# A change to a kernel

A Trainium2 kernel in Tile for eight cores. Each change is traced through the code before it is run; then its result is given, and at the end why.

## The inputs

From the reference program:

~~~python
kernel_name = 'mk_seq_preln_d1_jaxref_r4_71f852'
_drawn_inputs = setup_float32
def setup_float32(seed: int=0):
    np.random.seed(seed)
    _w = jnp.asarray
    def _L0_attn_setup():
        import jax, jax.numpy as jnp
        import numpy as np
        D_MODEL = 256
        N_HEADS = 16
        D_K = D_MODEL // N_HEADS
        SEQ = 1024
        BATCH = 2
        LOCAL_WINDOW = 128
        SCALE = 1.0 / float(np.sqrt(D_K))
        INIT = 1.0 / float(np.sqrt(D_MODEL))
        def _local_mask(seq_len: int) -> jnp.ndarray:
            i = jnp.arange(seq_len)[:, None]
            j = jnp.arange(seq_len)[None, :]
            return (j <= i) & (j >= i - LOCAL_WINDOW)
        key = jax.random.key(0)
        ks = jax.random.split(key, 9)
        mk = lambda k: jax.random.normal(k, (D_MODEL, D_MODEL), dtype=jnp.float32) * INIT
        return {'x': jax.random.normal(ks[0], (BATCH, SEQ, D_MODEL), dtype=jnp.float32), 'Wq': mk(ks[1]), 'bq': jnp.zeros((D_MODEL,), jnp.float32), 'Wk': mk(ks[2]), 'bk': jnp.zeros((D_MODEL,), jnp.float32), 'Wv': mk(ks[3]), 'bv': jnp.zeros((D_MODEL,), jnp.float32), 'Wo': mk(ks[4]), 'bo': jnp.zeros((D_MODEL,), jnp.float32)}
    _L0_attn_in = _L0_attn_setup()
    def _L0_ffn_setup():
        import jax, jax.numpy as jnp
        import numpy as np
        key = jax.random.key(0)
        kx, kw = jax.random.split(key)
        x = jax.random.normal(kx, (32, 1024, 256), dtype=jnp.float32)
        weight = jax.random.normal(kw, (256, 256), dtype=jnp.float32) * 0.01
        return {'x': x, 'weight': weight}
    _L0_ffn_in = _L0_ffn_setup()
    _d = {'L0_attn_x': _L0_attn_in['x'], 'L0_attn_Wq': _L0_attn_in['Wq'], 'L0_attn_bq': _L0_attn_in['bq'], 'L0_attn_Wk': _L0_attn_in['Wk'], 'L0_attn_bk': _L0_attn_in['bk'], 'L0_attn_Wv': _L0_attn_in['Wv'], 'L0_attn_bv': _L0_attn_in['bv'], 'L0_attn_Wo': _L0_attn_in['Wo'], 'L0_attn_bo': _L0_attn_in['bo'], 'L0_ffn_weight': _L0_ffn_in['weight']}
    _x0 = _d['L0_attn_x']
    _d['L0_attn_x'] = jax.random.normal(jax.random.fold_in(jax.random.key(0), 1), (8, 1024, 256), dtype=_x0.dtype)
    del _x0
    return _d
def setup_float32(seed=0):
    import zlib
    import numpy as np
    out = dict(_drawn_inputs(seed))
    spreads = {'L0_attn_bq': (0.0, 0.539),
     'L0_attn_bk': (0.0, 0.8),
     'L0_attn_bv': (0.0, 0.1),
     'L0_attn_bo': (0.0, 0.1)}
    factors = {}
    for name, (base, spread) in spreads.items():
        noise = np.random.default_rng([zlib.crc32(name.encode()), seed]).standard_normal(out[name].shape)
        drawn = base * np.exp(spread * noise) if base else spread * noise
        out[name] = jnp.asarray(drawn.astype(out[name].dtype))
    for name, factor in factors.items():
        out[name] = (out[name] * factor).astype(out[name].dtype)
    return out
def setup_inputs():
    return {k: jnp.asarray(v).astype(jnp.bfloat16) for k, v in setup_float32(0).items()}
~~~

## The kernel

This version passes the check below.

~~~python
from concourse import mybir, bass
import concourse.tile as tile
F32 = mybir.dt.float32
BF16 = mybir.dt.bfloat16
ALU = mybir.AluOpType
ACTF = mybir.ActivationFunctionType
AX = mybir.AxisListType
PS = bass.MemoryType.PSUM
S = 1024
D = 256
H = 16
NT = 8
EPS_LN = 1e-5
EPS_ATT = 1e-9
SCALE = 0.25
def input_shard_spec():
    return {"L0_attn_x": (("core_a", "core_b", "hbm"), None, None)}
def kernel(tc, ins, outs):
    nc = tc.nc
    x = ins["L0_attn_x"]
    out = outs[0]
    pid = nc.sync.partition_id()
    with (
        tc.sbuf_pool(name="const", bufs=1) as cp,
        tc.sbuf_pool(name="work", bufs=3) as wp,
        tc.tile_pool(name="ps_s", bufs=2, space=PS) as ps_s,
        tc.tile_pool(name="ps_c", bufs=1, space=PS) as ps_c,
        tc.tile_pool(name="ps_m", bufs=3, space=PS) as ps_m,
    ):
        x_sb = cp.tile([128, NT, D], BF16, name="x_sb")
        xr = x[0].rearrange("(t p) d -> p t d", p=128)
        w_sb = {}
        for n in ("q", "k", "v", "o"):
            w_sb[n] = cp.tile([128, 2, D], BF16, name=f"w{n}_sb")
        w_sb["f"] = cp.tile([128, 2, D], BF16, name="wf_sb")
        wsrc = {"q": "L0_attn_Wq", "k": "L0_attn_Wk", "v": "L0_attn_Wv", "o": "L0_attn_Wo", "f": "L0_ffn_weight"}
        def loadw(eng, n):
            eng.dma_start(out=w_sb[n][:], in_=ins[wsrc[n]].rearrange("(c p) i -> p c i", p=128))
        nc.sync.dma_start(out=x_sb[:, 0:2], in_=xr[:, 0:2])
        loadw(nc.scalar, "q")
        nc.sync.dma_start(out=x_sb[:, 2:4], in_=xr[:, 2:4])
        loadw(nc.scalar, "k")
        nc.sync.dma_start(out=x_sb[:, 4:8], in_=xr[:, 4:8])
        loadw(nc.scalar, "v")
        bq = cp.tile([128, 2], BF16, name="bq")
        bk = cp.tile([128, 2], BF16, name="bk")
        bv = cp.tile([128, 2], BF16, name="bv")
        bo = cp.tile([1, D], BF16, name="bo")
        with nc.allow_non_contiguous_dma(reason="bias columns"):
            nc.sync.dma_start(out=bq[:], in_=ins["L0_attn_bq"].rearrange("(c p) -> p c", p=128))
            nc.sync.dma_start(out=bk[:], in_=ins["L0_attn_bk"].rearrange("(c p) -> p c", p=128))
            nc.sync.dma_start(out=bv[:], in_=ins["L0_attn_bv"].rearrange("(c p) -> p c", p=128))
        nc.sync.dma_start(out=bo[:], in_=ins["L0_attn_bo"].rearrange("(o d) -> o d", o=1))
        loadw(nc.scalar, "o")
        loadw(nc.scalar, "f")
        ident = cp.tile([128, 128], BF16, name="ident")
        nc.gpsimd.memset(ident[:], 1.0)
        nc.gpsimd.affine_select(out=ident[:], in_=ident[:], pattern=[[-1, 128]], compare_op=ALU.is_equal,
                                fill=0.0, base=0, channel_multiplier=1)
        tri = cp.tile([128, 128], BF16, name="tri")
        nc.gpsimd.memset(tri[:], 1.0)
        nc.gpsimd.affine_select(out=tri[:], in_=tri[:], pattern=[[1, 128]], compare_op=ALU.is_ge,
                                fill=0.0, base=0, channel_multiplier=-1)
        mhalf = cp.tile([128, NT], F32, name="mhalf")
        nc.gpsimd.memset(mhalf[:], -0.5)
        ones_r = cp.tile([1, 128], BF16, name="ones_r")
        nc.gpsimd.memset(ones_r[:], 1.0)
        ones_c = cp.tile([128, 1], BF16, name="ones_c")
        nc.gpsimd.memset(ones_c[:], 1.0)
        hm = cp.tile([128, 2], F32, name="hm")
        hmi = cp.tile([128, 8, 16], F32, name="hmi")
        hrow = cp.tile([128, 8, 16], BF16, name="hrow")
        nc.gpsimd.memset(hrow[:], 0.0)
        nc.gpsimd.memset(hrow[:, 0:8:2], 1.0)
        bqf = cp.tile([128, 2], F32, name="bqf")
        bkf = cp.tile([128, 2], F32, name="bkf")
        nc.vector.tensor_copy(bqf[:], bq[:])
        nc.vector.tensor_copy(bkf[:], bk[:])
        pt = ps_m.tile([128, 512], F32, name="pm", tag="pm")
        nc.tensor.matmul(pt[:, 0:1], hrow[0:1].rearrange("p a b -> p (a b)"), ones_r[0:1, 0:1], start=True, stop=True)
        nc.vector.tensor_copy(hm[:, 0:1], pt[:, 0:1])
        nc.vector.tensor_scalar(out=hm[:, 1:2], in0=hm[:, 0:1], scalar1=-1.0, scalar2=1.0, op0=ALU.mult, op1=ALU.add)
        wT = {}
        wf_s = cp.tile([128, 2, D], BF16, name="wf_s")
        wf_n = cp.tile([128, 2, D], BF16, name="wf_n")
        nc.gpsimd.tensor_scalar(out=wf_s[:], in0=w_sb["f"][:], scalar1=0.0, scalar2=None, op0=ALU.is_gt)
        nc.gpsimd.tensor_scalar(out=wf_n[:], in0=w_sb["f"][:], scalar1=0.0, scalar2=None, op0=ALU.is_lt)
        nc.gpsimd.tensor_tensor(out=wf_s[:], in0=wf_s[:], in1=wf_n[:], op=ALU.subtract)
        w_src = dict(w_sb)
        w_src["f"] = wf_s
        def make_wT(n):
            t = cp.tile([128, 2, D], BF16, name=f"w{n}T")
            p = ps_m.tile([128, 2, D], BF16, name="pmb", tag="pm")
            for ic in range(2):
                for oc in range(2):
                    nc.tensor.transpose(p[:, ic, oc * 128:(oc + 1) * 128],
                                        w_src[n][:, oc, ic * 128:(ic + 1) * 128], ident[:])
            nc.scalar.copy(out=t[:], in_=p[:])
            wT[n] = t
        xn = cp.tile([128, NT, D], BF16, name="xn")
        xnT = cp.tile([128, 2, S], BF16, name="xnT")
        st = cp.tile([128, NT, 6], F32, name="st1")
        mv = cp.tile([128, NT, 2], F32, name="mv1")
        rs = cp.tile([128, NT], F32, name="rs1")
        def layer_norm(src, dst, t0, n, st, mv, rs):
            for t in range(t0, t0 + n):
                nc.vector.bn_stats(out=st[:, t], in_=src(t))
                nc.vector.bn_aggr(out=mv[:, t], in_=st[:, t])
            tmp = wp.tile([128, n], F32, name="lntmp", tag="lntmp")
            nc.vector.tensor_scalar(out=tmp[:], in0=mv[:, t0:t0 + n, 1], scalar1=EPS_LN, scalar2=None, op0=ALU.add)
            nc.gpsimd.tensor_tensor(out=rs[:, t0:t0 + n], in0=tmp[:], in1=mhalf[:, 0:n], op=ALU.pow)
            for t in range(t0, t0 + n):
                nc.vector.tensor_scalar(out=dst(t), in0=src(t), scalar1=mv[:, t, 0:1], scalar2=rs[:, t:t + 1],
                                        op0=ALU.subtract, op1=ALU.mult)
        qT = cp.tile([128, 2, S], BF16, name="qT")
        kTe = cp.tile([128, 2, S], BF16, name="kTe")
        kTo = cp.tile([128, 2, S], BF16, name="kTo")
        v17 = cp.tile([128, NT, H, 17], BF16, name="v17")
        nc.gpsimd.memset(v17[:, :, :, 16:17], 1.0)
        sx = cp.tile([128, 2], BF16, name="sx")
        for g in range(4):
            layer_norm(lambda t: x_sb[:, t], lambda t: xn[:, t], 2 * g, 2, st, mv, rs)
            p = ps_m.tile([128, 2, D], BF16, name="pmb", tag="pm")
            for t in (2 * g, 2 * g + 1):
                for ic in range(2):
                    nc.tensor.transpose(p[:, ic, (t - 2 * g) * 128:(t - 2 * g + 1) * 128],
                                        xn[:, t, ic * 128:(ic + 1) * 128], ident[:])
            nc.scalar.copy(out=xnT[:, :, g * 256:(g + 1) * 256], in_=p[:])
            if g == 0:
                make_wT("q")
                make_wT("k")
                make_wT("v")
        for hb in range(2):
            cs = slice(hb * 512, hb * 512 + 512)
            for oc in range(2):
                p = ps_m.tile([128, 512], F32, name="pm", tag="pm")
                for ic in range(2):
                    nc.tensor.matmul(p[:], wT["q"][:, ic, oc * 128:(oc + 1) * 128], xnT[:, ic, cs],
                                     start=ic == 0, stop=ic == 1)
                nc.vector.tensor_scalar(out=qT[:, oc, cs], in0=p[:], scalar1=bqf[:, oc:oc + 1], scalar2=None, op0=ALU.add)
                p = ps_m.tile([128, 512], F32, name="pm", tag="pm")
                for ic in range(2):
                    nc.tensor.matmul(p[:], wT["k"][:, ic, oc * 128:(oc + 1) * 128], xnT[:, ic, cs],
                                     start=ic == 0, stop=ic == 1)
                nc.vector.tensor_scalar(out=kTe[:, oc, cs], in0=p[:], scalar1=bkf[:, oc:oc + 1], scalar2=hm[:, 0:1],
                                        op0=ALU.add, op1=ALU.mult)
                nc.vector.tensor_scalar(out=kTo[:, oc, cs], in0=p[:], scalar1=bkf[:, oc:oc + 1], scalar2=hm[:, 1:2],
                                        op0=ALU.add, op1=ALU.mult)
            for t in range(4 * hb, 4 * hb + 4):
                p = ps_m.tile([128, 256], F32, name="pm", tag="pm")
                for ic in range(2):
                    nc.tensor.matmul(p[:], xnT[:, ic, t * 128:(t + 1) * 128], wT["v"][:, ic, :],
                                     start=ic == 0, stop=ic == 1)
                nc.vector.tensor_copy(v17[:, t, :, 0:16], p[:].rearrange("p (h d) -> p h d", h=H))
        make_wT("o")
        make_wT("f")
        p = ps_m.tile([128, 512], F32, name="pm", tag="pm")
        for ic in range(2):
            for t in range(NT):
                nc.tensor.matmul(p[:, ic:ic + 1], xn[:, t, ic * 128:(ic + 1) * 128], ones_c[:],
                                 start=t == 0, stop=t == NT - 1)
        nc.vector.tensor_copy(sx[:], p[:, 0:2])
        p = ps_m.tile([128, 512], F32, name="pm", tag="pm")
        for oc in range(2):
            for ic in range(2):
                nc.tensor.matmul(p[:, oc:oc + 1], wT["v"][:, ic, oc * 128:(oc + 1) * 128], sx[:, ic:ic + 1],
                                 start=ic == 0, stop=ic == 1)
        sv = cp.tile([128, 2], BF16, name="sv")
        svf = cp.tile([128, 2], F32, name="svf")
        nc.vector.scalar_tensor_tensor(out=svf[:], in0=bv[:], scalar=float(S), in1=p[:, 0:2], op0=ALU.mult, op1=ALU.add)
        nc.vector.tensor_scalar(out=sv[:], in0=svf[:], scalar1=EPS_ATT, scalar2=None, op0=ALU.mult)
        p = ps_m.tile([128, 512], F32, name="pm", tag="pm")
        for i, (col, c) in enumerate([(bv, 0), (bv, 1), (sv, 0), (sv, 1)]):
            nc.tensor.matmul(p[0:1, 0:D], col[:, c:c + 1], wT["o"][:, c, :], start=i == 0, stop=i == 3)
        brow = cp.tile([1, D], F32, name="brow")
        nc.vector.tensor_tensor(out=brow[:], in0=p[0:1, 0:D], in1=bo[:], op=ALU.add)
        brow_h = cp.tile([1, D], BF16, name="brow_h")
        brow_l = cp.tile([1, D], BF16, name="brow_l")
        nc.vector.tensor_copy(brow_h[:], brow[:])
        nc.vector.tensor_tensor(out=brow_l[:], in0=brow[:], in1=brow_h[:], op=ALU.subtract)
        pb = ps_m.tile([128, 512], F32, name="pm", tag="pm")
        nc.tensor.matmul(pb[:, 0:D], ones_r[:], brow_h[:], start=True, stop=False)
        nc.tensor.matmul(pb[:, 0:D], ones_r[:], brow_l[:], start=False, stop=True)
        bias_bc = cp.tile([128, D], F32, name="bias_bc")
        nc.vector.tensor_copy(bias_bc[:], pb[:, 0:D])
        xres = cp.tile([128, NT, D], F32, name="xres")
        for t in range(NT):
            nc.gpsimd.tensor_tensor(out=xres[:, t], in0=x_sb[:, t], in1=bias_bc[:], op=ALU.add)
        rden = cp.tile([128, NT, H], F32, name="rden")
        y = cp.tile([128, NT, D], F32, name="y")
        zn = cp.tile([128, NT, D], BF16, name="zn")
        st2 = cp.tile([128, NT, 6], F32, name="st2")
        mv2 = cp.tile([128, NT, 2], F32, name="mv2")
        rs2 = cp.tile([128, NT], F32, name="rs2")
        ob = cp.tile([128, NT, D], BF16, name="ob")
        every = cp.tile([128, 8, NT, D], BF16, name="every")
        def attention(j):
            pc = ps_c.tile([128, H, 17], F32, name="pc", tag="pc")
            qs = slice(j * 128, j * 128 + 128)
            kts = [j - 1, j] if j else [j]
            nk = len(kts)
            first = True
            for o in range(2):
                for rp in range(2):
                    sc = ps_s.tile([128, 2, 2, 2, 128], F32, name="sc", tag="sc")
                    for ri in range(2):
                        r = 2 * rp + ri
                        for e in range(2):
                            kT = kTe if e == 0 else kTo
                            for ki, kt in enumerate(kts):
                                nc.tensor.matmul(sc[:, ri, e, ki], kT[32 * r:32 * r + 32, o, kt * 128:(kt + 1) * 128],
                                                 qT[32 * r:32 * r + 32, o, qs], start=True, stop=True)
                    pr = wp.tile([128, 2, 2, 2, 128], BF16, name="pr", tag="pr")
                    for_ap = lambda t: (t[:].rearrange("p r e k q -> p (r e) k q")[:, :, 0:nk])
                    nc.scalar.activation(out=for_ap(pr), in_=for_ap(sc), func=ACTF.Exp, scale=SCALE)
                    cur = pr[:].rearrange("p r e k q -> p (r e) k q")[:, :, nk - 1]
                    nc.vector.tensor_tensor(out=cur, in0=cur, in1=tri[:].unsqueeze(1).broadcast_to([128, 4, 128]),
                                            op=ALU.mult)
                    if j:
                        prv = pr[:].rearrange("p r e k q -> p (r e) k q")[:, :, 0]
                        nc.gpsimd.affine_select(out=prv, in_=prv, pattern=[[0, 4], [-1, 128]], compare_op=ALU.is_ge,
                                                fill=0.0, base=0, channel_multiplier=1)
                    for ri in range(2):
                        for e in range(2):
                            h = o * 8 + (2 * rp + ri) * 2 + e
                            for ki, kt in enumerate(kts):
                                nc.tensor.matmul(pc[:, h], pr[:, ri, e, ki], v17[:, kt, h],
                                                 start=first, stop=ki == nk - 1, skip_group_check=True)
                                first = False
            nc.vector.reciprocal(out=rden[:, j], in_=pc[:, :, 16])
            cn = wp.tile([128, H, 16], BF16, name="cn", tag="cn")
            nc.vector.tensor_tensor(out=cn[:], in0=pc[:, :, 0:16],
                                    in1=rden[:, j].unsqueeze(2).broadcast_to([128, H, 16]), op=ALU.mult)
            p = ps_m.tile([128, 2, 128], BF16, name="pmb", tag="pm")
            cnf = cn[:].rearrange("p h d -> p (h d)")
            for ic in range(2):
                nc.tensor.transpose(p[:, ic], cnf[:, ic * 128:(ic + 1) * 128], ident[:])
            cT = wp.tile([128, 2, 128], BF16, name="cT", tag="cT")
            nc.vector.tensor_copy(cT[:], p[:])
            p = ps_m.tile([128, 256], F32, name="pm", tag="pm")
            for ic in range(2):
                nc.tensor.matmul(p[:], cT[:, ic], wT["o"][:, ic], start=ic == 0, stop=ic == 1)
            nc.vector.tensor_tensor(out=y[:, j], in0=p[:], in1=xres[:, j], op=ALU.add)
        def ffn(j):
            layer_norm(lambda t: y[:, t], lambda t: zn[:, t], j, 1, st2, mv2, rs2)
            p = ps_m.tile([128, 2, 128], BF16, name="pmb", tag="pm")
            for ic in range(2):
                nc.tensor.transpose(p[:, ic], zn[:, j, ic * 128:(ic + 1) * 128], ident[:])
            zT = wp.tile([128, 2, 128], BF16, name="zT", tag="zT")
            nc.vector.tensor_copy(zT[:], p[:])
            p = ps_m.tile([128, 256], F32, name="pm", tag="pm")
            for ic in range(2):
                nc.tensor.matmul(p[:], zT[:, ic], wT["f"][:, ic], start=ic == 0, stop=ic == 1)
            nc.vector.tensor_tensor(out=ob[:, j], in0=p[:], in1=y[:, j], op=ALU.add)
        def send(j0, n):
            with tc.collective(replica_groups=[list(range(8))], shared_outs=[every[:, :, j0:j0 + n]], sems=1) as cc:
                (recv,) = cc.sems
                inc = cc.remote_dma_broadcast_einops(every[:, :, j0:j0 + n], ob[:, j0:j0 + n], remote_sem=recv,
                                                     repeat="R p t d -> S p R t d")
                cc.wait_inc(recv, inc, acquire=[every[:, :, j0:j0 + n]])
        for j in range(NT):
            attention(j)
            ffn(j)
            if j % 2 == 1:
                send(j - 1, 2)
        with tc.If(pid == 0):
            for j0 in range(0, NT, 2):
                for r in range(8):
                    nc.sync.dma_start(out=out[r].rearrange("(t p) d -> p t d", p=128)[:, j0:j0 + 2],
                                      in_=every[:, r, j0:j0 + 2])
~~~

## The check

Each version is built for the chip and then run in the instruction-level simulator with its race detector on. The run must end, and the outputs must be finite and agree with the reference within bounds. A version can fail by a data race, a semaphore race, a deadlock, NaN or inf, wrong values, a read of memory that it has not written, or a refusal by the build. The simulator fills memory that was never written with NaN and refuses most reads of bytes that still belong to an earlier tile. Tile gives a tile its slot at its first write; tiles of one tag take their slots in the order in which the code first writes them, while other ready work may be reordered; a deadlock over slots is found when the kernel is built.

## Change 1, to the kernel above

~~~diff
--- before.py
+++ after.py
@@ -1,5 +1,12 @@
 from concourse import mybir, bass
 import concourse.tile as tile
+from concourse.libnrt import (
+    TRN2_NUM_CORES_PER_NODE,
+    PhysicalAddress,
+    get_dma_mask_from_physical,
+    logical_to_physical_core_id,
+)
+from concourse.kernels.custom_comms.operand import DstId, remote_transfer
 F32 = mybir.dt.float32
 BF16 = mybir.dt.bfloat16
 ALU = mybir.AluOpType
@@ -13,6 +20,8 @@
 EPS_LN = 1e-5
 EPS_ATT = 1e-9
 SCALE = 0.25
+CHUNKS = [(0, 2), (2, 2), (4, 2), (6, 1), (7, 1)]
+LAG = 2
 def input_shard_spec():
     return {"L0_attn_x": (("core_a", "core_b", "hbm"), None, None)}
 def kernel(tc, ins, outs):
@@ -22,211 +31,220 @@
     pid = nc.sync.partition_id()
     with (
         tc.sbuf_pool(name="const", bufs=1) as cp,
-        tc.sbuf_pool(name="work", bufs=3) as wp,
+        tc.sbuf_pool(name="work", bufs=2) as wp,
+        tc.sbuf_pool(name="prob", bufs=LAG + 2) as pp,
         tc.tile_pool(name="ps_s", bufs=2, space=PS) as ps_s,
-        tc.tile_pool(name="ps_c", bufs=1, space=PS) as ps_c,
-        tc.tile_pool(name="ps_m", bufs=3, space=PS) as ps_m,
+        tc.tile_pool(name="ps_c", bufs=2, space=PS) as ps_c,
+        tc.tile_pool(name="ps_m", bufs=2, space=PS) as ps_m,
     ):
         x_sb = cp.tile([128, NT, D], BF16, name="x_sb")
         xr = x[0].rearrange("(t p) d -> p t d", p=128)
-        w_sb = {}
-        for n in ("q", "k", "v", "o"):
-            w_sb[n] = cp.tile([128, 2, D], BF16, name=f"w{n}_sb")
-        w_sb["f"] = cp.tile([128, 2, D], BF16, name="wf_sb")
         wsrc = {"q": "L0_attn_Wq", "k": "L0_attn_Wk", "v": "L0_attn_Wv", "o": "L0_attn_Wo", "f": "L0_ffn_weight"}
+        w_sb = {n: cp.tile([128, 2, D], BF16, name=f"w{n}_sb") for n in wsrc}
         def loadw(eng, n):
             eng.dma_start(out=w_sb[n][:], in_=ins[wsrc[n]].rearrange("(c p) i -> p c i", p=128))
-        nc.sync.dma_start(out=x_sb[:, 0:2], in_=xr[:, 0:2])
+        b6 = cp.tile([6, 128], BF16, name="b6")
+        bo = cp.tile([1, D], BF16, name="bo")
+        for g in range(2):
+            nc.sync.dma_start(out=x_sb[:, 2 * g:2 * g + 2], in_=xr[:, 2 * g:2 * g + 2])
         loadw(nc.scalar, "q")
-        nc.sync.dma_start(out=x_sb[:, 2:4], in_=xr[:, 2:4])
         loadw(nc.scalar, "k")
+        for i, n in enumerate("qkv"):
+            nc.sync.dma_start(out=b6[2 * i:2 * i + 2, :], in_=ins[f"L0_attn_b{n}"].rearrange("(c p) -> c p", p=128))
         nc.sync.dma_start(out=x_sb[:, 4:8], in_=xr[:, 4:8])
-        loadw(nc.scalar, "v")
-        bq = cp.tile([128, 2], BF16, name="bq")
-        bk = cp.tile([128, 2], BF16, name="bk")
-        bv = cp.tile([128, 2], BF16, name="bv")
-        bo = cp.tile([1, D], BF16, name="bo")
-        with nc.allow_non_contiguous_dma(reason="bias columns"):
-            nc.sync.dma_start(out=bq[:], in_=ins["L0_attn_bq"].rearrange("(c p) -> p c", p=128))
-            nc.sync.dma_start(out=bk[:], in_=ins["L0_attn_bk"].rearrange("(c p) -> p c", p=128))
-            nc.sync.dma_start(out=bv[:], in_=ins["L0_attn_bv"].rearrange("(c p) -> p c", p=128))
         nc.sync.dma_start(out=bo[:], in_=ins["L0_attn_bo"].rearrange("(o d) -> o d", o=1))
-        loadw(nc.scalar, "o")
-        loadw(nc.scalar, "f")
+        warm = cp.tile([1, 2], F32, name="warm")
+        nc.vector.memset(warm[:], 0.0)
+        nc.scalar.activation(out=warm[:], in_=warm[:], func=ACTF.Exp)
         ident = cp.tile([128, 128], BF16, name="ident")
         nc.gpsimd.memset(ident[:], 1.0)
         nc.gpsimd.affine_select(out=ident[:], in_=ident[:], pattern=[[-1, 128]], compare_op=ALU.is_equal,
                                 fill=0.0, base=0, channel_multiplier=1)
-        tri = cp.tile([128, 128], BF16, name="tri")
-        nc.gpsimd.memset(tri[:], 1.0)
-        nc.gpsimd.affine_select(out=tri[:], in_=tri[:], pattern=[[1, 128]], compare_op=ALU.is_ge,
-                                fill=0.0, base=0, channel_multiplier=-1)
+        loadw(nc.gpsimd, "v")
+        loadw(nc.gpsimd, "o")
+        loadw(nc.gpsimd, "f")
         mhalf = cp.tile([128, NT], F32, name="mhalf")
-        nc.gpsimd.memset(mhalf[:], -0.5)
+        nc.vector.memset(mhalf[:], -0.5)
+        hm = cp.tile([128, 2], F32, name="hm")
+        nc.vector.memset(hm[:, 0:1], 0.0)
+        for r in range(4):
+            nc.vector.memset(hm[32 * r:32 * r + 16, 0:1], 1.0)
+        nc.vector.tensor_scalar(out=hm[:, 1:2], in0=hm[:, 0:1], scalar1=-1.0, scalar2=1.0, op0=ALU.mult, op1=ALU.add)
         ones_r = cp.tile([1, 128], BF16, name="ones_r")
-        nc.gpsimd.memset(ones_r[:], 1.0)
+        nc.vector.memset(ones_r[:], 1.0)
         ones_c = cp.tile([128, 1], BF16, name="ones_c")
-        nc.gpsimd.memset(ones_c[:], 1.0)
-        hm = cp.tile([128, 2], F32, name="hm")
-        hmi = cp.tile([128, 8, 16], F32, name="hmi")
-        hrow = cp.tile([128, 8, 16], BF16, name="hrow")
-        nc.gpsimd.memset(hrow[:], 0.0)
-        nc.gpsimd.memset(hrow[:, 0:8:2], 1.0)
-        bqf = cp.tile([128, 2], F32, name="bqf")
-        bkf = cp.tile([128, 2], F32, name="bkf")
-        nc.vector.tensor_copy(bqf[:], bq[:])
-        nc.vector.tensor_copy(bkf[:], bk[:])
-        pt = ps_m.tile([128, 512], F32, name="pm", tag="pm")
-        nc.tensor.matmul(pt[:, 0:1], hrow[0:1].rearrange("p a b -> p (a b)"), ones_r[0:1, 0:1], start=True, stop=True)
-        nc.vector.tensor_copy(hm[:, 0:1], pt[:, 0:1])
-        nc.vector.tensor_scalar(out=hm[:, 1:2], in0=hm[:, 0:1], scalar1=-1.0, scalar2=1.0, op0=ALU.mult, op1=ALU.add)
-        wT = {}
-        wf_s = cp.tile([128, 2, D], BF16, name="wf_s")
-        wf_n = cp.tile([128, 2, D], BF16, name="wf_n")
-        nc.gpsimd.tensor_scalar(out=wf_s[:], in0=w_sb["f"][:], scalar1=0.0, scalar2=None, op0=ALU.is_gt)
-        nc.gpsimd.tensor_scalar(out=wf_n[:], in0=w_sb["f"][:], scalar1=0.0, scalar2=None, op0=ALU.is_lt)
-        nc.gpsimd.tensor_tensor(out=wf_s[:], in0=wf_s[:], in1=wf_n[:], op=ALU.subtract)
-        w_src = dict(w_sb)
-        w_src["f"] = wf_s
-        def make_wT(n):
-            t = cp.tile([128, 2, D], BF16, name=f"w{n}T")
-            p = ps_m.tile([128, 2, D], BF16, name="pmb", tag="pm")
-            for ic in range(2):
-                for oc in range(2):
-                    nc.tensor.transpose(p[:, ic, oc * 128:(oc + 1) * 128],
-                                        w_src[n][:, oc, ic * 128:(ic + 1) * 128], ident[:])
-            nc.scalar.copy(out=t[:], in_=p[:])
-            wT[n] = t
+        nc.vector.memset(ones_c[:], 1.0)
         xn = cp.tile([128, NT, D], BF16, name="xn")
         xnT = cp.tile([128, 2, S], BF16, name="xnT")
         st = cp.tile([128, NT, 6], F32, name="st1")
         mv = cp.tile([128, NT, 2], F32, name="mv1")
         rs = cp.tile([128, NT], F32, name="rs1")
-        def layer_norm(src, dst, t0, n, st, mv, rs):
+        def ln_stats(src, t0, n, st, mv, rs):
             for t in range(t0, t0 + n):
                 nc.vector.bn_stats(out=st[:, t], in_=src(t))
                 nc.vector.bn_aggr(out=mv[:, t], in_=st[:, t])
-            tmp = wp.tile([128, n], F32, name="lntmp", tag="lntmp")
-            nc.vector.tensor_scalar(out=tmp[:], in0=mv[:, t0:t0 + n, 1], scalar1=EPS_LN, scalar2=None, op0=ALU.add)
-            nc.gpsimd.tensor_tensor(out=rs[:, t0:t0 + n], in0=tmp[:], in1=mhalf[:, 0:n], op=ALU.pow)
-            for t in range(t0, t0 + n):
-                nc.vector.tensor_scalar(out=dst(t), in0=src(t), scalar1=mv[:, t, 0:1], scalar2=rs[:, t:t + 1],
-                                        op0=ALU.subtract, op1=ALU.mult)
-        qT = cp.tile([128, 2, S], BF16, name="qT")
-        kTe = cp.tile([128, 2, S], BF16, name="kTe")
-        kTo = cp.tile([128, 2, S], BF16, name="kTo")
-        v17 = cp.tile([128, NT, H, 17], BF16, name="v17")
-        nc.gpsimd.memset(v17[:, :, :, 16:17], 1.0)
-        sx = cp.tile([128, 2], BF16, name="sx")
-        for g in range(4):
-            layer_norm(lambda t: x_sb[:, t], lambda t: xn[:, t], 2 * g, 2, st, mv, rs)
+            nc.gpsimd.scalar_tensor_tensor(out=rs[:, t0:t0 + n], in0=mv[:, t0:t0 + n, 1], scalar=EPS_LN,
+                                           in1=mhalf[:, 0:n], op0=ALU.add, op1=ALU.pow)
+        def ln_norm(src, dst, t, mv, rs):
+            nc.vector.tensor_scalar(out=dst(t), in0=src(t), scalar1=mv[:, t, 0:1], scalar2=rs[:, t:t + 1],
+                                    op0=ALU.subtract, op1=ALU.mult)
+        xs_ = lambda t: x_sb[:, t]
+        xn_ = lambda t: xn[:, t]
+        def ln1(g):
+            ln_stats(xs_, 2 * g, 2, st, mv, rs)
+            for t in (2 * g, 2 * g + 1):
+                ln_norm(xs_, xn_, t, mv, rs)
+        def ln1_T(g):
             p = ps_m.tile([128, 2, D], BF16, name="pmb", tag="pm")
             for t in (2 * g, 2 * g + 1):
                 for ic in range(2):
                     nc.tensor.transpose(p[:, ic, (t - 2 * g) * 128:(t - 2 * g + 1) * 128],
                                         xn[:, t, ic * 128:(ic + 1) * 128], ident[:])
             nc.scalar.copy(out=xnT[:, :, g * 256:(g + 1) * 256], in_=p[:])
-            if g == 0:
-                make_wT("q")
-                make_wT("k")
-                make_wT("v")
-        for hb in range(2):
+        wT = {}
+        w_src = dict(w_sb)
+        def make_wT(n):
+            t = cp.tile([128, 2, D], BF16, name=f"w{n}T")
+            p = ps_m.tile([128, 2, D], BF16, name="pmb", tag="pm")
+            for ic in range(2):
+                for oc in range(2):
+                    nc.tensor.transpose(p[:, ic, oc * 128:(oc + 1) * 128],
+                                        w_src[n][:, oc, ic * 128:(ic + 1) * 128], ident[:])
+            nc.scalar.copy(out=t[:], in_=p[:])
+            wT[n] = t
+        qT = cp.tile([128, 2, S], BF16, name="qT")
+        kTz = cp.tile([128, 2, 16, 2, 64], BF16, name="kTz")
+        vbd = cp.tile([128, 16, 8, 34], BF16, name="vbd")
+        bcol = cp.tile([128, 6], F32, name="bcol")
+        bcolb = cp.tile([128, 6], BF16, name="bcolb")
+        bkm = cp.tile([128, 2], F32, name="bkm")
+        def proj_qk(hb):
             cs = slice(hb * 512, hb * 512 + 512)
+            ks = slice(hb * 8, hb * 8 + 8)
             for oc in range(2):
                 p = ps_m.tile([128, 512], F32, name="pm", tag="pm")
                 for ic in range(2):
                     nc.tensor.matmul(p[:], wT["q"][:, ic, oc * 128:(oc + 1) * 128], xnT[:, ic, cs],
                                      start=ic == 0, stop=ic == 1)
-                nc.vector.tensor_scalar(out=qT[:, oc, cs], in0=p[:], scalar1=bqf[:, oc:oc + 1], scalar2=None, op0=ALU.add)
+                nc.scalar.activation(out=qT[:, oc, cs], in_=p[:], func=ACTF.Identity, bias=bcol[:, oc:oc + 1], scale=1.0)
                 p = ps_m.tile([128, 512], F32, name="pm", tag="pm")
                 for ic in range(2):
                     nc.tensor.matmul(p[:], wT["k"][:, ic, oc * 128:(oc + 1) * 128], xnT[:, ic, cs],
                                      start=ic == 0, stop=ic == 1)
-                nc.vector.tensor_scalar(out=kTe[:, oc, cs], in0=p[:], scalar1=bkf[:, oc:oc + 1], scalar2=hm[:, 0:1],
-                                        op0=ALU.add, op1=ALU.mult)
-                nc.vector.tensor_scalar(out=kTo[:, oc, cs], in0=p[:], scalar1=bkf[:, oc:oc + 1], scalar2=hm[:, 1:2],
-                                        op0=ALU.add, op1=ALU.mult)
-            for t in range(4 * hb, 4 * hb + 4):
-                p = ps_m.tile([128, 256], F32, name="pm", tag="pm")
-                for ic in range(2):
-                    nc.tensor.matmul(p[:], xnT[:, ic, t * 128:(t + 1) * 128], wT["v"][:, ic, :],
-                                     start=ic == 0, stop=ic == 1)
-                nc.vector.tensor_copy(v17[:, t, :, 0:16], p[:].rearrange("p (h d) -> p h d", h=H))
-        make_wT("o")
-        make_wT("f")
-        p = ps_m.tile([128, 512], F32, name="pm", tag="pm")
-        for ic in range(2):
-            for t in range(NT):
-                nc.tensor.matmul(p[:, ic:ic + 1], xn[:, t, ic * 128:(ic + 1) * 128], ones_c[:],
-                                 start=t == 0, stop=t == NT - 1)
-        nc.vector.tensor_copy(sx[:], p[:, 0:2])
-        p = ps_m.tile([128, 512], F32, name="pm", tag="pm")
-        for oc in range(2):
-            for ic in range(2):
-                nc.tensor.matmul(p[:, oc:oc + 1], wT["v"][:, ic, oc * 128:(oc + 1) * 128], sx[:, ic:ic + 1],
-                                 start=ic == 0, stop=ic == 1)
-        sv = cp.tile([128, 2], BF16, name="sv")
-        svf = cp.tile([128, 2], F32, name="svf")
-        nc.vector.scalar_tensor_tensor(out=svf[:], in0=bv[:], scalar=float(S), in1=p[:, 0:2], op0=ALU.mult, op1=ALU.add)
-        nc.vector.tensor_scalar(out=sv[:], in0=svf[:], scalar1=EPS_ATT, scalar2=None, op0=ALU.mult)
-        p = ps_m.tile([128, 512], F32, name="pm", tag="pm")
-        for i, (col, c) in enumerate([(bv, 0), (bv, 1), (sv, 0), (sv, 1)]):
-            nc.tensor.matmul(p[0:1, 0:D], col[:, c:c + 1], wT["o"][:, c, :], start=i == 0, stop=i == 3)
-        brow = cp.tile([1, D], F32, name="brow")
-        nc.vector.tensor_tensor(out=brow[:], in0=p[0:1, 0:D], in1=bo[:], op=ALU.add)
-        brow_h = cp.tile([1, D], BF16, name="brow_h")
-        brow_l = cp.tile([1, D], BF16, name="brow_l")
-        nc.vector.tensor_copy(brow_h[:], brow[:])
-        nc.vector.tensor_tensor(out=brow_l[:], in0=brow[:], in1=brow_h[:], op=ALU.subtract)
-        pb = ps_m.tile([128, 512], F32, name="pm", tag="pm")
-        nc.tensor.matmul(pb[:, 0:D], ones_r[:], brow_h[:], start=True, stop=False)
-        nc.tensor.matmul(pb[:, 0:D], ones_r[:], brow_l[:], start=False, stop=True)
-        bias_bc = cp.tile([128, D], F32, name="bias_bc")
-        nc.vector.tensor_copy(bias_bc[:], pb[:, 0:D])
-        xres = cp.tile([128, NT, D], F32, name="xres")
-        for t in range(NT):
-            nc.gpsimd.tensor_tensor(out=xres[:, t], in0=x_sb[:, t], in1=bias_bc[:], op=ALU.add)
+                pv = p[:].rearrange("p (k c) -> p k c", c=64)
+                nc.scalar.activation(out=kTz[:, oc, ks, 0, :], in_=pv, func=ACTF.Identity,
+                                     bias=bkm[:, oc:oc + 1], scale=hm[:, 0:1])
+                nc.vector.tensor_scalar(out=kTz[:, oc, ks, 1, :], in0=pv, scalar1=bcol[:, 2 + oc:3 + oc],
+                                        scalar2=hm[:, 1:2], op0=ALU.add, op1=ALU.mult)
+        def proj_v(g):
+            p = ps_m.tile([128, 4, 128], F32, name="pm", tag="pm")
+            for kk in range(4):
+                kap = 4 * g + kk
+                for s in range(2):
+                    for ic in range(2):
+                        rhs = wT["v"][:, ic].rearrange("p (a s d) -> p a s d", s=2, d=16)[:, :, s, :]
+                        nc.tensor.matmul(p[64 * s:64 * s + 64, kk].rearrange("p (a d) -> p a d", d=16),
+                                         xnT[:, ic, kap * 64:kap * 64 + 64], rhs, start=ic == 0, stop=ic == 1,
+                                         skip_group_check=True)
+            pv = p[:].rearrange("p k (a d) -> p k a d", d=16)
+            nc.scalar.copy(out=vbd[0:64, 4 * g:4 * g + 4, :, 0:16], in_=pv[0:64])
+            nc.vector.tensor_copy(vbd[64:128, 4 * g:4 * g + 4, :, 17:33], pv[64:128])
+        ln1(0)
+        ln1(1)
+        make_wT("q")
+        make_wT("k")
+        pt = ps_m.tile([128, 512], BF16, name="pmb", tag="pm")
+        nc.tensor.transpose(pt[:, 0:6], b6[:], ident[0:6, 0:6])
+        nc.vector.tensor_copy(bcol[:], pt[:, 0:6])
+        nc.vector.tensor_copy(bcolb[:], pt[:, 0:6])
+        nc.vector.tensor_scalar(out=bkm[:], in0=bcol[:, 2:4], scalar1=hm[:, 0:1], scalar2=None, op0=ALU.mult)
+        ln1_T(0)
+        ln1_T(1)
+        proj_qk(0)
+        tri = cp.tile([128, 2, 128], BF16, name="tri")
+        msk = cp.tile([128, 2, 64], BF16, name="msk")
+        nc.gpsimd.memset(tri[:], 1.0)
+        nc.gpsimd.affine_select(out=tri[:, 0], in_=tri[:, 0], pattern=[[1, 128]], compare_op=ALU.is_ge,
+                                fill=0.0, base=0, channel_multiplier=-1)
+        nc.gpsimd.affine_select(out=tri[:, 1], in_=tri[:, 1], pattern=[[-1, 128]], compare_op=ALU.is_ge,
+                                fill=0.0, base=0, channel_multiplier=1)
+        for s in range(2):
+            nc.vector.tensor_copy(msk[64 * s:64 * s + 64], tri[64 * s:64 * s + 64, :, 64 * s:64 * s + 64])
+        for hb in range(2):
+            ks = slice(8 * hb, 8 * hb + 8)
+            nc.gpsimd.memset(vbd[:, ks], 0.0)
+            nc.gpsimd.memset(vbd[0:64, ks, :, 16:17], 1.0)
+            nc.gpsimd.memset(vbd[64:128, ks, :, 33:34], 1.0)
+        make_wT("v")
+        proj_v(0)
+        proj_v(1)
+        pcs = {}
+        started = set()
+        prs = {}
         rden = cp.tile([128, NT, H], F32, name="rden")
+        def get_pc(j):
+            if j not in pcs:
+                pcs[j] = ps_c.tile([128, 8, 34], F32, name="pc", tag="pc")
+            return pcs[j]
+        def units(t, r):
+            if t < NT - 1:
+                return [(o, 2 * t + b, b, 192 * o, 192) for b in range(2) for o in range(2)]
+            return ([(o, 14, r % 2, 128 * o, 128) for o in range(2)]
+                    + [(o, 15, r % 2, 256 + 64 * o, 64) for o in range(2)])
+        def scores(t, r, sc):
+            for (o, kap, b, off, w) in units(t, r):
+                nc.tensor.matmul(sc[:, b, off:off + w],
+                                 kTz[32 * r:32 * r + 32, o, kap].rearrange("p s c -> p (s c)"),
+                                 qT[32 * r:32 * r + 32, o, 64 * kap:64 * kap + w], start=True, stop=True)
+        def exp_mask(t, sc, pr):
+            nc.scalar.activation(out=pr[:], in_=sc[:, :, 0:384], func=ACTF.Exp, scale=SCALE)
+            if t < NT - 1:
+                v4 = pr[:].rearrange("p b (o c) -> p (b o) c", o=2)
+                nc.vector.tensor_tensor(out=v4[:, :, 0:64], in0=v4[:, :, 0:64],
+                                        in1=msk[:, 0].unsqueeze(1).broadcast_to([128, 4, 64]), op=ALU.mult)
+                nc.gpsimd.tensor_tensor(out=v4[:, :, 128:192], in0=v4[:, :, 128:192],
+                                        in1=msk[:, 1].unsqueeze(1).broadcast_to([128, 4, 64]), op=ALU.mult)
+            else:
+                for b in range(2):
+                    a = pr[:, b, 0:256].rearrange("p (o c) -> p o c", o=2)[:, :, 0:64]
+                    nc.vector.tensor_tensor(out=a, in0=a, in1=msk[:, 0].unsqueeze(1).broadcast_to([128, 2, 64]),
+                                            op=ALU.mult)
+                    a = pr[:, b, 256:384].rearrange("p (o c) -> p o c", o=2)
+                    nc.vector.tensor_tensor(out=a, in0=a, in1=msk[:, 0].unsqueeze(1).broadcast_to([128, 2, 64]),
+                                            op=ALU.mult)
+        def pv(t, r, pr):
+            def mm(j, lo, hi, u, c0, c1):
+                o, kap, b, off, w = u
+                p = get_pc(j)
+                nc.tensor.matmul(p[lo:hi, o * 4 + r], pr[:, b, off + c0:off + c1], vbd[:, kap, o * 4 + r],
+                                 start=j not in started, stop=True, skip_group_check=True)
+                assert j in started or (lo, hi) == (0, 128)
+                started.add(j)
+            us = units(t, r)
+            ev = [u for u in us if u[1] % 2 == 0]
+            od = [u for u in us if u[1] % 2 == 1]
+            for u in ev:
+                mm(t, 0, 128, u, 0, 128)
+            for u in od:
+                mm(t, 64, 128, u, 0, 64)
+            if t < NT - 1:
+                for u in od:
+                    mm(t + 1, 0, 128, u, 64, 192)
+                for u in ev:
+                    mm(t + 1, 0, 64, u, 128, 192)
         y = cp.tile([128, NT, D], F32, name="y")
         zn = cp.tile([128, NT, D], BF16, name="zn")
         st2 = cp.tile([128, NT, 6], F32, name="st2")
         mv2 = cp.tile([128, NT, 2], F32, name="mv2")
         rs2 = cp.tile([128, NT], F32, name="rs2")
-        ob = cp.tile([128, NT, D], BF16, name="ob")
-        every = cp.tile([128, 8, NT, D], BF16, name="every")
-        def attention(j):
-            pc = ps_c.tile([128, H, 17], F32, name="pc", tag="pc")
-            qs = slice(j * 128, j * 128 + 128)
-            kts = [j - 1, j] if j else [j]
-            nk = len(kts)
-            first = True
-            for o in range(2):
-                for rp in range(2):
-                    sc = ps_s.tile([128, 2, 2, 2, 128], F32, name="sc", tag="sc")
-                    for ri in range(2):
-                        r = 2 * rp + ri
-                        for e in range(2):
-                            kT = kTe if e == 0 else kTo
-                            for ki, kt in enumerate(kts):
-                                nc.tensor.matmul(sc[:, ri, e, ki], kT[32 * r:32 * r + 32, o, kt * 128:(kt + 1) * 128],
-                                                 qT[32 * r:32 * r + 32, o, qs], start=True, stop=True)
-                    pr = wp.tile([128, 2, 2, 2, 128], BF16, name="pr", tag="pr")
-                    for_ap = lambda t: (t[:].rearrange("p r e k q -> p (r e) k q")[:, :, 0:nk])
-                    nc.scalar.activation(out=for_ap(pr), in_=for_ap(sc), func=ACTF.Exp, scale=SCALE)
-                    cur = pr[:].rearrange("p r e k q -> p (r e) k q")[:, :, nk - 1]
-                    nc.vector.tensor_tensor(out=cur, in0=cur, in1=tri[:].unsqueeze(1).broadcast_to([128, 4, 128]),
-                                            op=ALU.mult)
-                    if j:
-                        prv = pr[:].rearrange("p r e k q -> p (r e) k q")[:, :, 0]
-                        nc.gpsimd.affine_select(out=prv, in_=prv, pattern=[[0, 4], [-1, 128]], compare_op=ALU.is_ge,
-                                                fill=0.0, base=0, channel_multiplier=1)
-                    for ri in range(2):
-                        for e in range(2):
-                            h = o * 8 + (2 * rp + ri) * 2 + e
-                            for ki, kt in enumerate(kts):
-                                nc.tensor.matmul(pc[:, h], pr[:, ri, e, ki], v17[:, kt, h],
-                                                 start=first, stop=ki == nk - 1, skip_group_check=True)
-                                first = False
+        obs = [cp.tile([128, n, D], BF16, name=f"ob{c}") for c, (j0, n) in enumerate(CHUNKS)]
+        evs = [cp.tile([128, 8, n, D], BF16, name=f"every{c}") for c, (j0, n) in enumerate(CHUNKS)]
+        chunk_of = {j0 + i: (c, i) for c, (j0, n) in enumerate(CHUNKS) for i in range(n)}
+        cns = {}
+        brow_h = cp.tile([1, D], BF16, name="brow_h")
+        brow_l = cp.tile([1, D], BF16, name="brow_l")
+        def tail_a(j):
+            pc = pcs[j][:].rearrange("p a (s e) -> p (a s) e", e=17)
             nc.vector.reciprocal(out=rden[:, j], in_=pc[:, :, 16])
             cn = wp.tile([128, H, 16], BF16, name="cn", tag="cn")
             nc.vector.tensor_tensor(out=cn[:], in0=pc[:, :, 0:16],
@@ -237,34 +255,125 @@
                 nc.tensor.transpose(p[:, ic], cnf[:, ic * 128:(ic + 1) * 128], ident[:])
             cT = wp.tile([128, 2, 128], BF16, name="cT", tag="cT")
             nc.vector.tensor_copy(cT[:], p[:])
+            cns[j] = cT
+        def tail_b(j):
+            cT = cns[j]
             p = ps_m.tile([128, 256], F32, name="pm", tag="pm")
-            for ic in range(2):
-                nc.tensor.matmul(p[:], cT[:, ic], wT["o"][:, ic], start=ic == 0, stop=ic == 1)
-            nc.vector.tensor_tensor(out=y[:, j], in0=p[:], in1=xres[:, j], op=ALU.add)
-        def ffn(j):
-            layer_norm(lambda t: y[:, t], lambda t: zn[:, t], j, 1, st2, mv2, rs2)
+            nc.tensor.matmul(p[:], ones_r[:], brow_h[:], start=True, stop=False)
+            nc.tensor.matmul(p[:], ones_r[:], brow_l[:], start=False, stop=False)
+            for ic in range(2):
+                nc.tensor.matmul(p[:], cT[:, ic], wT["o"][:, ic], start=False, stop=ic == 1)
+            nc.vector.tensor_tensor(out=y[:, j], in0=p[:], in1=x_sb[:, j], op=ALU.add)
+            ln_stats(lambda t: y[:, t], j, 1, st2, mv2, rs2)
+        def tail_c(j):
+            ln_norm(lambda t: y[:, t], lambda t: zn[:, t], j, mv2, rs2)
             p = ps_m.tile([128, 2, 128], BF16, name="pmb", tag="pm")
             for ic in range(2):
                 nc.tensor.transpose(p[:, ic], zn[:, j, ic * 128:(ic + 1) * 128], ident[:])
             zT = wp.tile([128, 2, 128], BF16, name="zT", tag="zT")
             nc.vector.tensor_copy(zT[:], p[:])
+            cns[j] = zT
+        def tail_d(j):
+            zT = cns.pop(j)
             p = ps_m.tile([128, 256], F32, name="pm", tag="pm")
             for ic in range(2):
                 nc.tensor.matmul(p[:], zT[:, ic], wT["f"][:, ic], start=ic == 0, stop=ic == 1)
-            nc.vector.tensor_tensor(out=ob[:, j], in0=p[:], in1=y[:, j], op=ALU.add)
-        def send(j0, n):
-            with tc.collective(replica_groups=[list(range(8))], shared_outs=[every[:, :, j0:j0 + n]], sems=1) as cc:
-                (recv,) = cc.sems
-                inc = cc.remote_dma_broadcast_einops(every[:, :, j0:j0 + n], ob[:, j0:j0 + n], remote_sem=recv,
-                                                     repeat="R p t d -> S p R t d")
-                cc.wait_inc(recv, inc, acquire=[every[:, :, j0:j0 + n]])
-        for j in range(NT):
-            attention(j)
-            ffn(j)
-            if j % 2 == 1:
-                send(j - 1, 2)
-        with tc.If(pid == 0):
-            for j0 in range(0, NT, 2):
-                for r in range(8):
-                    nc.sync.dma_start(out=out[r].rearrange("(t p) d -> p t d", p=128)[:, j0:j0 + 2],
-                                      in_=every[:, r, j0:j0 + 2])
+            c, i = chunk_of[j]
+            nc.vector.tensor_tensor(out=obs[c][:, i], in0=p[:], in1=y[:, j], op=ALU.add)
+        def signs():
+            a = cp.tile([128, 2, D], BF16, name="wf_s")
+            b = cp.tile([128, 2, D], BF16, name="wf_n")
+            nc.vector.tensor_scalar(out=a[:], in0=w_sb["f"][:], scalar1=0.0, scalar2=None, op0=ALU.is_gt)
+            nc.vector.tensor_scalar(out=b[:], in0=w_sb["f"][:], scalar1=0.0, scalar2=None, op0=ALU.is_lt)
+            nc.vector.tensor_tensor(out=a[:], in0=a[:], in1=b[:], op=ALU.subtract)
+            w_src["f"] = a
+        def bias_row():
+            p = ps_m.tile([128, 512], F32, name="pm", tag="pm")
+            for ic in range(2):
+                for t in range(NT):
+                    nc.tensor.matmul(p[:, ic:ic + 1], xn[:, t, ic * 128:(ic + 1) * 128], ones_c[:],
+                                     start=t == 0, stop=t == NT - 1)
+            sx = cp.tile([128, 2], BF16, name="sx")
+            nc.vector.tensor_copy(sx[:], p[:, 0:2])
+            p = ps_m.tile([128, 512], F32, name="pm", tag="pm")
+            for oc in range(2):
+                for ic in range(2):
+                    nc.tensor.matmul(p[:, oc:oc + 1], wT["v"][:, ic, oc * 128:(oc + 1) * 128], sx[:, ic:ic + 1],
+                                     start=ic == 0, stop=ic == 1)
+            sv = cp.tile([128, 2], BF16, name="sv")
+            svf = cp.tile([128, 2], F32, name="svf")
+            nc.vector.scalar_tensor_tensor(out=svf[:], in0=bcol[:, 4:6], scalar=float(S), in1=p[:, 0:2],
+                                           op0=ALU.mult, op1=ALU.add)
+            nc.vector.tensor_scalar(out=sv[:], in0=svf[:], scalar1=EPS_ATT, scalar2=None, op0=ALU.mult)
+            p = ps_m.tile([128, 512], F32, name="pm", tag="pm")
+            for i, (col, c) in enumerate([(bcolb, 4), (bcolb, 5), (sv, 0), (sv, 1)]):
+                nc.tensor.matmul(p[0:1, 0:D], col[:, c:c + 1], wT["o"][:, c % 2, :], start=i == 0, stop=i == 3)
+            brow = cp.tile([1, D], F32, name="brow")
+            nc.vector.tensor_tensor(out=brow[:], in0=p[0:1, 0:D], in1=bo[:], op=ALU.add)
+            nc.vector.tensor_copy(brow_h[:], brow[:])
+            nc.vector.tensor_tensor(out=brow_l[:], in0=brow[:], in1=brow_h[:], op=ALU.subtract)
+        extra = {i: [] for i in range(80)}
+        extra[0] += [lambda: ln1(2), lambda: ln1_T(2)]
+        extra[1] += [lambda: ln1(3), lambda: ln1_T(3)]
+        extra[2] += [lambda: proj_qk(1)]
+        extra[3] += [lambda: make_wT("o")]
+        extra[4] += [bias_row]
+        extra[5] += [lambda: proj_v(2)]
+        extra[6] += [lambda: proj_v(3)]
+        extra[7] += [signs, lambda: make_wT("f")]
+        with tc.collective(replica_groups=[list(range(8))], shared_outs=[e[:] for e in evs], sems=len(CHUNKS)) as tcc:
+            def send(c):
+                j0, n = CHUNKS[c]
+                for arm in tc.SwitchCoreId([mybir.EngineType.Pool], n=2 * TRN2_NUM_CORES_PER_NODE):
+                    rank = arm.logical % 8
+                    base = arm.logical - rank
+                    phys = [logical_to_physical_core_id(base + r, arm.node_id_4 & 1, trn_type="TRN2")
+                            for r in range(8)]
+                    if rank:
+                        pa = PhysicalAddress.from_phys(phys[0])
+                        tcc.remote_dma_fused([remote_transfer(
+                            dst_ids=[DstId(rid=pa.rid, pnc=pa.pnc)],
+                            dma_engine_mask=get_dma_mask_from_physical(phys[rank], phys[0]),
+                            remote_sem=tcc.sems[c].sem,
+                            src=obs[c][:], dst=evs[c][:, rank])])
+                    else:
+                        total = sum(bin(get_dma_mask_from_physical(phys[r], phys[0])).count("1") for r in range(1, 8))
+                        tcc.wait_inc(tcc.sems[c], total, acquire=[evs[c][:]])
+                with tc.If(pid == 0):
+                    nc.sync.dma_start(out=out[0].rearrange("(t p) d -> p t d", p=128)[:, j0:j0 + n], in_=obs[c][:])
+                    for r in range(1, 8):
+                        nc.sync.dma_start(out=out[r].rearrange("(t p) d -> p t d", p=128)[:, j0:j0 + n],
+                                          in_=evs[c][:, r])
+            NG = 4 * (NT - 1) + 2
+            def groups(g):
+                return (g // 4, [g % 4]) if g < 4 * (NT - 1) else (NT - 1, [2 * (g - 28), 2 * (g - 28) + 1])
+            done_g = {}
+            for j in range(NT):
+                done_g[j] = (4 * j + 3 if j < NT - 1 else NG - 1) + LAG
+            tails = {}
+            for j in range(NT):
+                g = done_g[j]
+                last = j >= NT - 2
+                for k, f in enumerate((tail_a, tail_b, tail_c, tail_d)):
+                    slot = g + (k if not last else min(k, 99))
+                    tails.setdefault(slot, []).append((f, j))
+                c, i = chunk_of[j]
+                if i == CHUNKS[c][1] - 1:
+                    tails.setdefault(slot + 1, []).append((lambda j: send(chunk_of[j][0]), j))
+            for g in range(NG + LAG + 8):
+                if g < NG:
+                    t, rs_ = groups(g)
+                    sc = ps_s.tile([128, 2, 512], F32, name="sc", tag="sc")
+                    pr = pp.tile([128, 2, 384], BF16, name="pr", tag="pr")
+                    for r in rs_:
+                        scores(t, r, sc)
+                    exp_mask(t, sc, pr)
+                    prs[g] = pr
+                if 0 <= g - LAG < NG:
+                    t, rs_ = groups(g - LAG)
+                    for r in rs_:
+                        pv(t, r, prs[g - LAG])
+                for f, j in tails.get(g, []):
+                    f(j)
+                for f in extra[g]:
+                    f()
~~~

### Trace

1. The diff, in order.
 - Imports, `CHUNKS` and `LAG`.
 - Pools: `wp` 2 buffers, new `pp` 4, `ps_s` 2, `ps_c` 2, `ps_m` 2.
 - Loads: biases go to `b6`, and v, o, f move to the gpsimd queue.
 - Constants: `hm` and `mhalf` by VectorE, `tri` doubled, `msk` new.
 - Layer norm: one GpSimd `scalar_tensor_tensor`.
 - `kTe`/`kTo` become `kTz` in 64-key blocks, and `v17` becomes the block-diagonal `vbd`.
 - Attention becomes `units`, `scores`, `exp_mask` and `pv` with a lag of two groups.
 - The bias goes into PSUM, and the tail splits into `tail_a` to `tail_d`.
 - The broadcast becomes sends to rank 0, on five semaphores inside one collective.

2. PSUM space. `sc` [128,2,512] F32 takes two banks, so `ps_s` takes 4. `pc` is 8*34*4 = 1088 bytes, one bank, twice. `ps_m` takes 2. The sum is 8 of 8. SBUF does not grow: `evs` total 32 KiB, as `every` did; `pp` is 4*1536 bytes.

3. Biases. Rows 0 to 5 of `b6` are q0, q1, k0, k1, v0, v1. `nc.tensor.transpose(pt[:, 0:6], b6[:], ident[0:6, 0:6])` gives columns in that order, with an even count of 2-byte elements. q uses `bcol[:, oc]`, k uses `2 + oc`, and v uses `4:6`. `bkm` is the k bias times `hm[:, 0]`, so `k*hm + bk*hm` in the ScalarE write equals the masked sum. `hm` is zeroed, then set at partitions 0, 32, 64 and 96 for 16 rows, which marks the even heads. All is written before its first read.

4. Does the score geometry keep the window? Key block kap holds keys 64kap to 64kap+63, and allowed queries run to 64kap+191: width 192. At t=0 the queries reach 256; at t=6, kap=13, 832+192 = 1024. At t=7 the widths are 128 and 64, ending at 1024. The first 64 columns need q >= k, from `tri[:, 0]`; columns 128 to 191 need q <= k, from `tri[:, 1]`. The `msk` copy takes the diagonal block of each half, so partitions 64 to 127 repeat the pattern. The middle 64 columns need none. For t=7 both diagonal blocks are masked. The window holds.

5. Does `exp_mask` read unwritten PSUM? For t<7, each bank b receives offsets 0 and 192, width 192: all 384 columns. For t=7, bank r%2 receives 0, 128, 256 and 320 with widths 128, 128, 64, 64: again 384. Nothing is missing.

6. Row tiles. `scores` uses rows 32r. The Trainium skill's PSUM page says different row tiles must not write one bank at once. For t<7 a group holds one r; the next group uses the other slot. For t=7, r=0 writes bank 0 and r=1 bank 1. Reuse of a slot comes after the exponential has read it. In `tail_b` the one-row matmuls start at row 0, overlapping the full-array matmul, so they do not form a disjoint row-tile pair.

7. `vbd`. It is zeroed, columns 16 and 33 are set on their halves, then `proj_v` writes 0:16 on the lower half and 17:33 on the upper. The s slice of `wT["v"]` picks even or odd heads, so a = o*4+r and h = 2a+s. In `proj_v`, each `start` clears bits in its own two quadrants while earlier kk groups there are already finished; data stays. The odd half lands on partitions 64 to 127.

8. `pv` accumulation. For t=0, r=0, the first matmul is kap 0 onto tile 0, partitions 0:128, `start` true: all four quadrants' bits clear. Later columns find clear bits and overwrite. Then kap 1, c 0:64, adds on partitions 64:128. For tile 1, the odd unit covers 0:128 first and starts the bank; the even unit's columns 128:192 add on 0:64. Group (1,0) then adds kap 2 and 3. For t=7, kap 14 covers 128 queries and kap 15 adds on the upper half. Every head column of every tile gets a full-width write first, and the assert holds. Could a column's matmul precede the starting one? All go through the PE queue in written order, with the starter in the earliest `pr` group.

9. Slots. `pr` lives for g, g-1 and g-2 with four buffers. Tile 0 of `pc` is last read in `tail_a(0)` at g=5; tile 2 is first written at g=6, after it in the code. Tile 7 finishes at g=31. `cT` and `zT` live one trip each; tiles 6 and 7 overlap by two trips, with two buffers. Each `pm` is read before a third is needed. No slot cycle appears.

10. Late work in `extra`. `proj_qk(1)` at g=2 follows `ln1_T(3)` at g=1; its first reader is t=3, g=12. `proj_v(2)` at g=5 precedes kap 8, read at g=18. `make_wT("o")` at 3 and `bias_row` at 4 precede `tail_b(0)` at 6. `make_wT("f")` at 7 precedes `tail_d(0)` at 8. `c % 2` maps 4, 5 to weight halves 0, 1. The last send is at slot 35, inside 40 trips.

11. Tail. `pc` of [8,34] regroups as [16,17], so column 16 is each head's denominator. `y` adds `x_sb` to a PSUM sum already holding `brow_h` and `brow_l`, equal to the old `xres`. GpSimd's `scalar_tensor_tensor` reads only SBUF; whether the builder offers `pow` there in that form is not printed, though the old `tensor_tensor` used `pow` on GpSimd.

12. Sends. Ranks 1 to 7 write disjoint `evs[c][:, rank]` on core 0, each chunk with its own semaphore. Does the wait cover all of them? `total` sums the mask bits over r = 1 to 7, so it needs every sender if each engine adds one. Per-engine increments of `remote_dma_fused` are left out. `acquire=[evs[c][:]]` orders the output DMAs after the wait. Rank 0's row comes from `obs[c]`, so the unwritten `evs[c][:, 0]` is never read. Each chunk buffer is used once, so no sender overwrites one being read. No sender waits on core 0's chunk wait, so no cycle forms across cores; the entry handshake of the collective is not printed.

13. Weighing. No numerical or slot fault was found. The riskiest new access is core 0's read of `evs[c][:, r]`, closed by `tcc.wait_inc(tcc.sems[c], total, acquire=[evs[c][:]])`. The remaining doubt is the hand-made transfer inside the switch, and after it a build refusal. A pass is forecast.

Verdict before the run: it passes the check (chance of passing: 75 in 100).

### Result

The version was refused by the build.

~~~text
ValueError: I-168: Engine Pool is invalid for TensorScalarPtr instruction. Must be DVE. A scalar_tensor_tensor runs only on the Vector engine (DVE), and the compiler refuses the program. Use nc.vector.scalar_tensor_tensor
~~~

## Trying a fix

The message says that `scalar_tensor_tensor` was issued on Pool, that it builds a TensorScalarPtr instruction there, and that only the Vector engine may run it. The line is `nc.gpsimd.scalar_tensor_tensor` in `ln_stats`, where the change fused the old VectorE add of `EPS_LN` with the old GpSimd `pow`. The first call of `ln1(0)` already issues it. Step 11 doubted `pow` in this form, but the engine is what is refused. The other `scalar_tensor_tensor`, for `svf` in `bias_row`, is on `nc.vector` and legal. A repair has to supply `(var + EPS_LN) ** -0.5` by instructions each engine accepts. The former pair was built in the passing kernel on these operands. Moving the fused form to VectorE would rest on `pow` there, which no printed line uses.

~~~diff
--- before.py
+++ after.py
@@ -84,6 +84,7 @@
                 nc.vector.bn_stats(out=st[:, t], in_=src(t))
                 nc.vector.bn_aggr(out=mv[:, t], in_=st[:, t])
-            nc.gpsimd.scalar_tensor_tensor(out=rs[:, t0:t0 + n], in0=mv[:, t0:t0 + n, 1], scalar=EPS_LN,
-                                           in1=mhalf[:, 0:n], op0=ALU.add, op1=ALU.pow)
+            tmp = wp.tile([128, n], F32, name="lntmp", tag="lntmp")
+            nc.vector.tensor_scalar(out=tmp[:], in0=mv[:, t0:t0 + n, 1], scalar1=EPS_LN, scalar2=None, op0=ALU.add)
+            nc.gpsimd.tensor_tensor(out=rs[:, t0:t0 + n], in0=tmp[:], in1=mhalf[:, 0:n], op=ALU.pow)
         def ln_norm(src, dst, t, mv, rs):
             nc.vector.tensor_scalar(out=dst(t), in0=src(t), scalar1=mv[:, t, 0:1], scalar2=rs[:, t:t + 1],
~~~

Both instructions have the engines, dtypes and operand shapes of the kernel that passed, so the refusal should go and the values stay. The new tag `lntmp` takes two small SBUF slots in `wp`; each tile has one write and one read right after it, so no slot cycle forms. The refusal came at the first layer norm, so nothing later has been built: the switch arms, `remote_dma_fused` and the `total` counts may hide a second fault. That is the main doubt. Chance of passing: 66 in 100.

The patched version was refused by the build.

~~~text
ValueError: After the barrier signal I-308 (kernel.py:325), a core can reach the end of the program without waiting for the barrier (by arm 4 of any switch_core_id). On that path, issue one of the tc.collective's transfers or signals, or call its wait_entry_barrier.
~~~

### A second try, on top of the first

The `scalar_tensor_tensor` refusal is gone, so the first cause was right; it hid this fault. Barrier signal I-308 (kernel.py:325) is followed by a path, arm 4, that ends without the barrier's wait. In `send`, an arm with nonzero `rank` calls `remote_dma_fused`, one of the cures listed. A `rank` 0 arm calls only `wait_inc`, which announces a count and executes nothing, so arm 4 is likely such an arm. The old broadcast gave every core a transfer; the one-way sends set this off. A repair has to give that path a transfer, a signal or `wait_entry_barrier`, whose required `synchronizes` has no printed value. A chunk 0 transfer from rank 0 into rank 1's unread row 0 uses printed calls only. Rank 1 has to announce its count; core 0's `total` is unchanged.

~~~diff
--- before.py
+++ after.py
@@ -331,12 +331,16 @@
                     phys = [logical_to_physical_core_id(base + r, arm.node_id_4 & 1, trn_type="TRN2")
                             for r in range(8)]
-                    if rank:
-                        pa = PhysicalAddress.from_phys(phys[0])
+                    if rank or c == 0:
+                        peer = 0 if rank else 1
+                        pa = PhysicalAddress.from_phys(phys[peer])
                         tcc.remote_dma_fused([remote_transfer(
                             dst_ids=[DstId(rid=pa.rid, pnc=pa.pnc)],
-                            dma_engine_mask=get_dma_mask_from_physical(phys[rank], phys[0]),
+                            dma_engine_mask=get_dma_mask_from_physical(phys[rank], phys[peer]),
                             remote_sem=tcc.sems[c].sem,
                             src=obs[c][:], dst=evs[c][:, rank])])
-                    else:
+                    if rank == 1 and c == 0:
+                        back = bin(get_dma_mask_from_physical(phys[0], phys[1])).count("1")
+                        tcc.wait_inc(tcc.sems[c], back, acquire=[evs[c][:]])
+                    if rank == 0:
                         total = sum(bin(get_dma_mask_from_physical(phys[r], phys[0])).count("1") for r in range(1, 8))
                         tcc.wait_inc(tcc.sems[c], total, acquire=[evs[c][:]])
~~~

Every arm now issues a transfer for chunk 0, so the path the message names should be closed. The extra transfer writes a row that no output DMA reads, and its source is only read afterwards. Rank 1 announces the mask's bit count, and the join pads it to core 0's `total`, so its end covers the increments. The doubts are whether each engine adds one, which `total` assumed already, and unseen rules of the switch and the fused transfer. Chance of passing: 62 in 100.

The patched version passed the check.

The run confirms the two patches together: the check accepts the VectorE add with the GpSimd `pow`, and an entry path for `rank` 0. Which `rank` the message's arm 4 has is not printed; the run bears out the `rank` 0 arm, since no other arm gained a transfer, signal or barrier wait. It was not run on a chip, and no run tested the parts of the send hunk apart. The patch cures both faults. It gives up the fused layer-norm form and strictly one-way sends, adding one unread chunk-0 transfer to rank 1 with its count. `wait_entry_barrier` in the `rank` 0 arm, which the message offers, is another cure and was not tried.

## Why change 1 failed

The first rule comes from the build: the engine is judged for the instruction, whatever its ALU operations. Before the change the add was a `tensor_scalar` on VectorE and the `pow` a `tensor_tensor` on GpSimd, so neither was the restricted form.

The second rule comes from the build too: a core that signals a collective's entry barrier has to meet its wait whichever arm of a `SwitchCoreId` it takes, through a transfer, a signal or an explicit wait. Previously `remote_dma_broadcast_einops` ran on all eight cores and supplied it.

On a chip. The build refuses this version, so no program exists and nothing reaches a chip.

The trace in hindsight. Step 11 met the first line and passed over it. It asked "whether the builder offers `pow` there in that form" and noted that the operands lie in SBUF. The doubt fell mainly on the ALU operation, and not on the instruction and its engine. The printed code gave the contrast: the only other `scalar_tensor_tensor`, for `svf`, is on `nc.vector` before and after the change, while the GpSimd one was new.

Step 12 came near the second fault and left it at "the entry handshake of the collective is not printed". It is right that `acquire=[evs[c][:]]` orders the output DMAs after the count. But it asked who waits for whom, and not whether each arm of the switch does something that waits for the entry barrier; the `rank` 0 arm had only an announcement. The patched version gives that arm a transfer for chunk 0.

Step 13 named the read of `evs[c][:, r]` as the riskiest access and put a build refusal last, while both faults were build refusals.

To carry over. When a change fuses instructions or moves one to another engine, check the instruction itself against that engine, apart from its ALU operations and memories: `scalar_tensor_tensor` runs only on VectorE, although `tensor_tensor` with `pow` is accepted on GpSimd. When a broadcast becomes one-way sends, check that a core which only receives still waits for the collective's entry barrier; a default `wait_inc` alone does not supply that wait.
